# A change to a kernel

A Trainium2 kernel in raw Bass. Each change is traced through the code before it is run; then its result is given, and at the end why.

## The inputs

From the reference program:

~~~python
kernel_name = 'mk_gps_d1_gnn_r8_327e21'
~~~

The reference program's inputs, by name, type and shape:

~~~text
x: float32 [6250, 256]
src: int32 [100000]
dst: int32 [100000]
edge_type_3: int32 [100000]
node_type_4: int32 [6250]
L0_gnn_W_Q: float32 [3, 4, 8, 32, 32]
L0_gnn_W_K: float32 [3, 4, 8, 32, 32]
L0_gnn_W_V: float32 [3, 4, 8, 32, 32]
L0_gnn_W_E: float32 [3, 3, 8, 32, 32]
L0_gnn_mu: float32 [3, 8, 3]
L0_gnn_Wo: float32 [3, 256, 256]
L0_gnn_bo: float32 [3, 256]
L0_gnn_ln1_g: float32 [3, 256]
L0_gnn_ln1_b: float32 [3, 256]
L0_gnn_ln2_g: float32 [3, 256]
L0_gnn_ln2_b: float32 [3, 256]
L0_gnn_w1: float32 [3, 256, 1024]
L0_gnn_b1: float32 [3, 1024]
L0_gnn_w2: float32 [3, 1024, 256]
L0_gnn_b2: float32 [3, 256]
L0_gnn_out_g: float32 [256]
L0_gnn_out_b: float32 [256]
L0_mix_wq: float32 [256, 256]
L0_mix_wk: float32 [256, 256]
L0_mix_wv: float32 [256, 256]
L0_mix_wo: float32 [256, 256]
L0_mix_bo: float32 [256]
L0_mix_ln_k_g: float32 [64]
L0_mix_ln_k_b: float32 [64]
L0_mix_ln_v_g: float32 [64]
L0_mix_ln_v_b: float32 [64]
L0_ffn_Wr: float32 [256, 8]
L0_ffn_br: float32 [8]
L0_ffn_W1: float32 [8, 256, 256]
L0_ffn_b1: float32 [8, 256]
L0_ffn_g1: float32 [8, 256]
L0_ffn_be1: float32 [8, 256]
L0_ffn_m1: float32 [8, 256]
L0_ffn_v1: float32 [8, 256]
L0_ffn_W2: float32 [8, 256, 256]
L0_ffn_b2: float32 [8, 256]
L0_ffn_g2: float32 [8, 256]
L0_ffn_be2: float32 [8, 256]
L0_ffn_m2: float32 [8, 256]
L0_ffn_v2: float32 [8, 256]
L0_ffn_Wo: float32 [8, 256, 256]
L0_ffn_bo: float32 [8, 256]
~~~

## The kernel

This version passes the check below. Parts that the changes do not touch are left out, as marked.

~~~python
from contextlib import ExitStack, contextmanager
import numpy as np
import concourse.bass as bass
from concourse import mybir
ALU = mybir.AluOpType
ACT = mybir.ActivationFunctionType
F32 = mybir.dt.float32
BF16 = mybir.dt.bfloat16
I32 = mybir.dt.int32
AX = mybir.AxisListType.X
P = 128
N, E, D = 6250, 100000, 256
L, H, HD, TN, TE = 3, 8, 32, 4, 3
FF = 4 * D
NX, HE = 8, 256
MH, MD = 4, 64
CH = 512
NCH = -(-N // CH)
NB = CH // P
NP = NCH * CH
BLK = -(-N // P)
TILES = 784
EP = TILES * P
V = TILES + BLK - 1
VP = 104
VJ = V // VP
SC = 16
VK = V // SC
RW = D + H
# ... lines 30 to 37 stand in the diff
    return bass.ds(start, size)
@contextmanager
def stage(nc, name, names, pool_dmas=False):
    with ExitStack() as ctx:
        s = {n: ctx.enter_context(nc.semaphore(f"{name}_{n}")) for n in names.split()}
        with nc.Block() as block:
            yield block, s
        with nc.Block() as clear:
            if pool_dmas:
                @clear.gpsimd
                def _(pool):
                    pool.dma_reset()
                    for x in s.values():
                        pool.sem_clear(x)
            else:
                @clear.sync
                def _(sp):
                    for x in s.values():
                        sp.sem_clear(x)
class Arena:
    def __init__(self, tensor, words):
        self.tensor, self.words, self.at = tensor, words, 0
    def take(self, shape, dtype=F32, parts=P):
# ... lines 61 to 63 left out
        ap = self.tensor[0:parts, self.at:self.at + words]
        self.at += words
        assert self.at <= self.words, (self.at, self.words)
# ... lines 67 to 76 left out
def along(ap, axis, count):
    ap = ap.unsqueeze(axis)
# ... lines 79 to 81 left out
def build_constants(nc, k):
    with stage(nc, "const", "filled made ident") as (block, s):
# ... lines 84 to 106 left out
def build_visits(nc, k, src, dst, edge_type, node_type, dram):
# ... lines 108 to 120 left out
    with stage(nc, "tiles", "edges comb_last made comb_made reach stored_comb stored_reach types shifted typed") as (block, s):
        @block.sync
        def _(sp):
            for to, of in ((src_t, src), (dst_t, dst), (et_t, edge_type)):
                sp.dma_start(to[0:T, :], of.rearrange("(p f) -> p f", p=T)).then_inc(s["edges"], 16)
# ... lines 126 to 141 left out
        def _(dve):
            dve.wait_ge(s["edges"], 48)
# ... lines 144 to 153 left out
            dve.tensor_tensor(reach[0:T], blk_f[0:T], tile_no[0:T], ALU.add).then_inc(s["reach"], 1)
# ... lines 155 to 159 left out
    with stage(nc, "visits", "reach below count index got rel m1 m2 stored tile off turned copied last", True) as (block, s):
        @block.sync
        def _(sp):
# ... lines 163 to 167 left out
            for end in (0, 1 + V * P):
                sp.dma_start(dram.key[end:end + 1].unsqueeze(0), k.minus_col[1:2, 0:1]).then_inc(s["stored"], 16)
            with nc.allow_non_contiguous_dma(reason="once, a word per visit"):
                sp.dma_start(dram.blocks_i.rearrange("(j p) -> p j", p=VP), block_i[0:VP]).then_inc(s["stored"], 16)
# ... lines 172 to 174 left out
        def _(dve):
            dve.wait_ge(s["reach"], 16)
            for j in range(VJ):
# ... lines 178 to 182 left out
                dve.tensor_reduce(tile_of[0:VP, j:j + 1], below[0:VP], AX, ALU.add).then_inc(s["count"], 1)
            dve.wait_ge(s["count"], VJ)
            dve.tensor_copy(tile_idx[0:VP], tile_of[0:VP]).then_inc(s["index"], 1)
            dve.tensor_tensor(block_of[0:VP], visit_no[0:VP], tile_of[0:VP], ALU.subtract).then_inc(s["tile"], 1)
            dve.wait_ge(s["tile"], 1)
            dve.tensor_copy(block_i[0:VP], block_of[0:VP])
            dve.tensor_scalar(block_off[0:VP], block_of[0:VP], -float(P), None, ALU.mult).then_inc(s["off"], 1)
# ... lines 190 to 192 left out
            dve.tensor_tensor(keyrel[0:VP], dst_v, along(block_off[0:VP], 2, P), ALU.add).then_inc(s["rel"], 1)
# ... lines 194 to 197 left out
            dve.tensor_tensor(key[0:VP], dst_v, over[0:VP], ALU.add).then_inc(s["m2"], 1)
# ... lines 199 to 201 left out
            dve.tensor_tensor(key[0:VP], key[0:VP], over[0:VP], ALU.add).then_inc(s["last"], 1)
            for n, to in enumerate((k.idx_key, k.keycol)):
                for half in range(2):
                    dve.wait_ge(s["turned"], 2 * n + half + 1)
                    dve.tensor_copy(to[:, half * 4 * VP:(half + 1) * 4 * VP],
# ... lines 207 to 215 left out
        def _(pe):
            pe.wait_ge(s["got"], 16 * VJ)
            pe.wait_ge(s["rel"], 1)
            for n in range(2):
                for half in range(2):
                    for q in range(4):
                        j = half * 4 + q
                        of = got[0:VP, j, 0:P] if n == 0 else keyrel[0:VP, j, :]
                        t = pe.transpose(k.psum[:, 2 * n + half, q * VP:(q + 1) * VP], of, k.ident[0:VP, 0:VP])
                    t.then_inc(s["turned"], 1)
    a = Arena(k.arena, k.words)
    blocks_all = a.take([V])
    key_run = a.take([VK, P + 2])
# ... lines 229 to 239 stand in the diff
                             ).then_inc(s["keys"], 16)
# ... lines 241 to 246 stand in the diff
            by_quad = blocks_all[0:1, :].rearrange("p (n q) -> p n q", q=4)
# ... lines 248 to 258 stand in the diff
            dve.tensor_scalar(k.breaks[:, :, :], differ, -BIG, None, ALU.mult).then_inc(s["pen"], 1)
            dve.wait_ge(s["pen"], 1)
            for n in range(2):
                dve.tensor_reduce(edge[n], k.breaks[:, :, n:n + P], AX, ALU.min).then_inc(s["edges"], 1)
            for n in range(2):
                for half in range(2):
                    dve.wait_ge(s["turned"], 2 * n + half + 1)
                    dve.tensor_copy(k.edges[0:H, n].rearrange("p w v -> p v w")[:, half * H:(half + 1) * H],
                                    k.psum[0:H, 2 * n + half, 0:H * VK].rearrange("p (v w) -> p v w", v=H))
            dve.wait_ge(s["first"], 1)
            dve.tensor_copy(k.first_key[0:H, :], k.psum[0:H, 4, 0:VK])
        @block.tensor
        def _(pe):
            for n in range(2):
                pe.wait_ge(s["edges"], n + 1)
                for v in range(SC):
                    t = pe.matmul(k.psum[0:H, 2 * n + v // H, (v % H) * VK:(v % H + 1) * VK],
                                  k.ident[:, v * H:(v + 1) * H], edge[n], start=True, stop=True)
                    if v % H == H - 1:
                        t.then_inc(s["turned"], 1)
            pe.matmul(k.psum[0:H, 4, 0:VK], k.ones[0:1, 0:H], k.keycol[0:1, 0:V:SC], start=True, stop=True
                      ).then_inc(s["first"], 1)
# ... lines 281 to 291 left out
def norm_rows(dve, s, tag, n, x, out, moments, rstd, scale=None, shift=None):
    dve.wait_ge(s[f"{tag}_rstd"], n)
    for q in range(NB):
        ins = dve.tensor_scalar(out[:, q, :], x[:, q, :], moments[:, q, 0:1], rstd[:, q:q + 1],
                                ALU.subtract, ALU.mult)
    ins.then_inc(s[f"{tag}_unit"], 1)
    if scale is not None:
# ... lines 299 to 301 left out
        dve.tensor_tensor(out, out, along(shift, 1, NB), ALU.add).then_inc(s[f"{tag}_shifted"], 1)
# ... lines 303 to 305 left out
def inverse_root(pool, s, tag, n, moments, rstd, eps, minus_half):
    step = lambda name: s[f"{tag}_{name}"]
    pool.wait_ge(step("moments"), n)
    pool.tensor_tensor(rstd, moments[:, :, 1], eps, ALU.add).then_inc(step("eps"), 1)
# ... lines 310 to 323 left out
def build_input_norm(nc, k, x, dram):
    a = Arena(k.arena, k.words)
    rows = a.take([NP // P, D])
    unit, stats, moments, rstd = ([a.take(shape) for _ in range(2)] for shape in ([NB, D], [NB, 6], [NB, 2], [NB]))
    eps, minus_half = a.take([NB]), a.take([NB])
    with stage(nc, "innorm", "loaded stored0 stored1 consts passed " + norm_sems("ln")) as (block, s):
        s_stored = [s["stored0"], s["stored1"]]
        @block.sync
        def _(sp):
            sp.dma_start(rows, x.rearrange("(b p) d -> p b d", p=P)).then_inc(s["loaded"], 16)
# ... lines 334 to 341 left out
        def _(dve):
            def chunk(c):
                return rows[:, ds(c * NB, NB), :]
            def measure(c, b):
                norm_moments(dve, s, "ln", c + 1, chunk(c), stats[b], moments[b])
# ... lines 347 to 351 left out
            dve.wait_ge(s["loaded"], 16)
# ... lines 353 to 363 left out
def build_type_weights(nc, k, w, layer, weights):
# ... lines 365 to 370 left out
    with stage(nc, "typew", "loaded turned copied merged") as (block, s):
        @block.sync
        def _(sp):
            for t in range(TN):
                part = slice(t * HD, (t + 1) * HD)
                for of, to in ((w["W_Q"], weights[part, :, 0:HD]), (w["W_V"], weights[part, :, HD:2 * HD]),
                               (w["W_K"], wk[part])):
                    sp.dma_start(to, of[ds(layer, 1), t].rearrange("a h d e -> (a d) h e")).then_inc(s["loaded"], 16)
        @block.scalar
        def _(act):
            for e in range(TE):
                act.dma_start(we[:, :, e, :],
                              w["W_E"][ds(layer, 1), e].rearrange("a h d e -> (a d) h e")).then_inc(s["loaded"], 16)
            act.dma_start(mu, w["mu"][ds(layer, 1)].rearrange("a h t -> (a h t)").partition_broadcast(P)
                          ).then_inc(s["loaded"], 16)
        @block.tensor
        def _(pe):
            pe.wait_ge(s["loaded"], 16 * (3 * TN + TE + 1))
            for h in range(H):
                t = pe.transpose(k.psum[0:HD, h // 4, (h % 4) * P:(h % 4 + 1) * P], wk[:, h, :], k.ident[:, :])
            t.then_inc(s["turned"], 1)
# ... lines 392 to 397 left out
        def _(dve):
            dve.wait_ge(s["turned"], 1)
            dve.tensor_copy(wkT, k.psum[0:HD, 0:2, :].rearrange("p b (h n) -> p (b h) n", n=P)).then_inc(s["copied"], 1)
            dve.wait_ge(s["merged"], 1)
            dve.wait_ge(s["loaded"], 16 * (3 * TN + TE + 1))
# ... lines 403 to 407 left out
def build_rows(nc, k, weights, dram):
# ... lines 409 to 416 left out
    with stage(nc, "rows", names, True) as (block, s):
# ... lines 418 to 427 left out
        def _(sp):
            def step(n, b, i, one, two):
                sp.wait_ge(s["evac_lo"], n + 3)
                sp.wait_ge(s["evac_hi"], n + 3)
                rows = dram.rows[ds(n * P * TE, P * TE), :].rearrange("(p e) d -> p e d", e=TE)
                sp.dma_start(rows[:, :, 0:D], k_row[b].rearrange("p (e d) -> p e d", e=TE)).then_inc(s_k[b], 16)
                sp.dma_start(rows[:, :, D:KV], along(v_row[b], 1, TE)).then_inc(s_v[b], 16)
# ... lines 435 to 437 left out
            for b in range(2):
                sp.wait_ge(s_k[b], 16 * ((BLK + 1 - b) // 2))
                sp.wait_ge(s_v[b], 16 * ((BLK + 1 - b) // 2))
        @block.gpsimd
        def _(pool):
            def load(n, b):
                pool.dma_start(x[b], dram.state[ds(n * P, P), :]).then_inc(s_x[b], 16)
# ... lines 445 to 451 left out
            for b in range(2):
                pool.wait_ge(s_x[b], 16 * ((BLK + 1 - b) // 2))
        @block.vector
        def _(dve):
# ... lines 456 to 462 left out
            def step(n, b, i, one, two):
                if two:
                    dve.wait_ge(s["turned"], n + 1)
# ... lines 466 to 474 left out
        def _(act):
            def copy(n, b):
                act.wait_ge(s["turned"], n + 1)
                act.copy(placedT[b].rearrange("p h n -> p (h n)"),
                         k.psum[:, 0:2, :].rearrange("p a b -> p (a b)")).then_inc(s["copied"], 1)
            def step(n, b, i, one, two):
                if one:
                    act.wait_ge(s["multiplied"], n)
                    copy(n + 1, 1 - b)
# ... lines 484 to 486 left out
                move(act.copy, n, b, 0)
                move(act.copy, n, b, 2).then_inc(s["evac_lo"], 1)
            copy(0, 0)
            in_slots(act, BLK, step)
        @block.tensor
        def _(pe):
            def turn(n, b):
# ... lines 494 to 497 left out
                t.then_inc(s["turned"], 1)
            def step(n, b, i, one, two):
                pe.wait_ge(s["copied"], n + 1)
                if one:
# ... lines 502 to 509 left out
            in_slots(pe, BLK, step)
# ... lines 511 to 514 left out
def build_edges(nc, k, w, layer, dram):
    a = Arena(k.arena, k.words)
    ring = a.take([4 * RING, KV + H])
    cols = [a.take([4 * P], BF16) for _ in range(4)]
    away = [a.take([4 * P], BF16) for _ in range(2)]
    pick_t = [a.take([4, P]) for _ in range(2)]
    pick = [a.take([4, P]) for _ in range(2)]
    scores = [a.take([P]) for _ in range(2)]
    floor, both, ahead, most, less = a.take([P]), a.take([2 * P]), a.take([P]), a.take([P]), a.take([P])
    ends, heads, enter = a.take([2, SC]), a.take([2, SC]), a.take([2])
# ... lines 525 to 531 stand in the diff
    def keys(n):
# ... lines 533 to 541 stand in the diff
        " ".join([f"kv{j}" for j in range(RING)] + [f"cols{j}" for j in range(4)])
    with stage(nc, "edges", names, True) as (block, s):
        s_kv, s_cols = [s[f"kv{j}"] for j in range(RING)], [s[f"cols{j}"] for j in range(4)]
        @block.sync
        def _(sp):
            def load_cols(n):
                if n >= 4:
                    sp.wait_ge(s["pick_t"], n - 3)
                sp.dma_start(cols[n % 4], dram.keyrow[4 * n:4 * n + 4, :].rearrange("v s -> (v s)")
# ... lines 551 to 554 left out
            lay = ds(layer, 1)
            for n, to in vec.items():
                sp.dma_start(to, w[n][lay, :].rearrange("a d -> (a d)").partition_broadcast(P)).then_inc(s["weights_in"], 16)
# ... lines 558 to 562 left out
            for n in range(4, NQ):
# ... lines 564 to 566 left out
        def _(pool):
            for n in range(NQ):
                if n >= RING:
                    pool.wait_ge(s["summed"], 2 * (n - RING) + 2)
                for q in range(4):
                    m = 4 * n + q
                    pool.indirect_dma_start(
                        out=slots(n)[:, q, 0:KV], out_offset=None, in_=dram.rows,
                        in_offset=bass.IndirectOffsetOnAxis(ap=k.idx_key[:, m:m + 1], axis=0)
# ... lines 576 to 598 stand in the diff
                    act.activation(decay[0:H], gap[0:H], ACT.Exp, scale=-1.0).then_inc(s["decay"], 1)
                act.wait_ge(s["less"], c + 1)
                first = 4 * c % RING
                split = min(4, RING - first)
                for lo, hi in ((0, split), (split, 4)):
                    if lo < hi:
                        at = 4 * ((first + lo) % RING)
                        ins = act.activation(ring[:, at:at + 4 * (hi - lo), KV:KV + H],
                                             less[:, lo * 4 * H:hi * 4 * H].rearrange("p (v h) -> p v h", h=H),
# ... lines 608 to 623 stand in the diff
                for q in range(4):
# ... lines 625 to 647 stand in the diff
                    pe.wait_ge(s["floored"], c)
                pe.transpose(k.psum[:, MISC, turned_at:turned_at + P], scores[c % 2], k.ident[:, :]).then_inc(s["turned"], 1)
            def to_heads(c):
                pe.wait_ge(s["spread"], c + 1)
                if c:
                    pe.wait_ge(s["chained"], 2 * c)
                pe.matmul(k.psum[0:H, MISC, ends_at:ends_at + 2 * SC], k.sel[:, :], ends.rearrange("p a v -> p (a v)"),
                          start=True, stop=True).then_inc(s["chain_in"], 1)
            def to_visits(c):
                pe.wait_ge(s["chained"], 2 * c + 2)
                if c:
                    pe.wait_ge(s["masked"], c)
                pe.matmul(k.psum[:, MISC, heads_at:heads_at + SC], k.sel_back[0:H, :], k.forward[0:H, SC * c:SC * c + SC],
                          start=True, stop=True)
                pe.matmul(k.psum[:, MISC, heads_at + SC:heads_at + 2 * SC], k.sel_back[0:H, :],
                          backward[c % 2][0:H, 1:SC + 1], start=True, stop=True).then_inc(s["handed"], 1)
            def turn_most(c):
                pe.wait_ge(s["most"], c + 1)
                if c:
                    pe.wait_ge(s["less"], c)
                pe.transpose(k.psum[:, MISC, most_at:most_at + P], most, k.ident[:, :]).then_inc(s["most_t"], 1)
            def make_factor(c):
                pe.wait_ge(s["diag"], c)
                if c >= 2:
                    pe.wait_ge(s["rescaled"], c - 1)
                pe.matmul(k.psum[:, MISC, factor_at:factor_at + H], hot[0:H], diag[0:H], start=True, stop=False)
# ... lines 674 to 695 stand in the diff
                if n >= 2:
                    dve.wait_ge(s["summed"], 2 * (n - 2) + 2)
                dve.tensor_tensor(pick[n % 2], along(k.iota_row[:, :], 1, 4),
                                  along(k.keycol[:, 4 * n:4 * n + 4], 2, P), ALU.is_equal).then_inc(s["picked"], 1)
            def multiply(n):
                dve.wait_ge(s["expanded"], n + 1)
                dve.wait_ge(s_kv[n % RING], 64 * (n // RING + 1))
                b = 2 * (n % 2)
                dve.tensor_tensor(keys(n), k.psum[:, b:b + 2, :].rearrange("p b (q d) -> p (b q) d", d=D), keys(n),
                                  ALU.mult).then_inc(s["multiplied"], 1)
            def reduce(n):
                dve.wait_ge(s["multiplied"], n + 1)
                at = (n % 4) * 4 * H
                dve.tensor_reduce(scores[n // 4 % 2][:, at:at + 4 * H].rearrange("p (q h) -> p q h", h=H),
                                  keys(n).rearrange("p q (h d) -> p q h d", h=H), AX, ALU.add).then_inc(s["reduced"], 1)
            def weigh(p):
                n = p // 2
                if p % 8 == 0:
                    dve.wait_ge(s["weights"], n // 4 + 1)
                rows = pair_of(p)[:, :, D:KV].rearrange("p q (h d) -> p q h d", h=H)
                dve.tensor_tensor(rows, rows, along(pair_of(p)[:, :, KV:KV + H], 3, HD), ALU.mult).then_inc(s["weighed"], 1)
            def add(p, block):
                dve.wait_ge(s["summed"], p + 1)
                if p:
                    dve.wait_ge(s["carried"], p)
                    dve.wait_ge(s["added"], p)
                if p % 8 == 0 and p:
                    dve.wait_ge(s["rescaled"], p // 8)
                row = k.sums[:, ds(block, 1), :].rearrange("p a n -> p (a n)")
                dve.scalar_tensor_tensor(row, row, k.started[:, p:p + 1], k.psum[:, A_BANK + p % 2, 0:RW],
                                         ALU.mult, ALU.add).then_inc(s["added"], 1)
            def rescale(c, block):
                dve.wait_ge(s["factor"], c)
                dve.wait_ge(s["carried"], 8 * c)
                dve.wait_ge(s["added"], 8 * c)
                row = k.sums[:, ds(block, 1), 0:D].rearrange("p a (h d) -> p (a h) d", h=H)
                dve.tensor_tensor(row, row, along(k.psum[:, MISC, factor_at:factor_at + H], 2, HD), ALU.mult)
                row = k.sums[:, ds(block, 1), D:RW].rearrange("p a h -> p (a h)")
                dve.tensor_tensor(row, row, k.psum[:, MISC, factor_at:factor_at + H], ALU.mult).then_inc(s["rescaled"], 1)
            def put_floor(c):
                dve.wait_ge(s["turned"], c + 1)
                dve.tensor_scalar(floor, k.psum[:, MISC, turned_at:turned_at + P], -1.0e9, None,
                                  ALU.max).then_inc(s["floored"], 1)
            def scan_tiles(c):
                dve.wait_ge(s["floored"], c + 1)
                dve.tensor_tensor_scan(both[:, 0:P], k.breaks[:, c, 0:P], floor, -BIG,
                                       ALU.add, ALU.max).then_inc(s["scanned"], 1)
                dve.tensor_tensor_scan(both[:, P:2 * P][:, ::-1], k.breaks[:, c, 1:P + 1][:, ::-1], floor[:, ::-1], -BIG,
                                       ALU.add, ALU.max).then_inc(s["scanned"], 1)
# ... lines 745 to 750 left out
            def chain(c):
                dve.wait_ge(s["chain_in"], c + 1)
                if c:
                    dve.wait_ge(s["chained"], 2 * c)
                dve.tensor_tensor_scan(k.forward[0:H, SC * c + 1:SC * c + SC + 1], k.edges[0:H, 0, c, :],
                                       k.psum[0:H, MISC, ends_at:ends_at + SC], k.forward[0:H, SC * c:SC * c + 1],
                                       ALU.add, ALU.max).then_inc(s["chained"], 1)
                if c >= 2:
                    dve.wait_ge(s["handed"], c - 1)
                dve.tensor_tensor_scan(backward[c % 2][0:H, 0:SC][:, ::-1], k.edges[0:H, 1, c, :][:, ::-1],
                                       k.psum[0:H, MISC, ends_at + SC:ends_at + 2 * SC][:, ::-1], -BIG,
                                       ALU.add, ALU.max).then_inc(s["chained"], 1)
            def mask_heads(c):
                dve.wait_ge(s["handed"], c + 1)
                dve.tensor_tensor(heads, along(k.own[:, :], 1, 2),
                                  k.psum[:, MISC, heads_at:heads_at + 2 * SC].rearrange("p (a v) -> p a v", a=2),
                                  ALU.mult).then_inc(s["masked"], 1)
            def enter_visits(c):
                dve.wait_ge(s["masked"], c + 1)
                dve.tensor_reduce(enter, heads, AX, ALU.add).then_inc(s["entered"], 1)
            def scan_forward(c):
                dve.wait_ge(s["entered"], c + 1)
                dve.tensor_tensor_scan(ahead, k.breaks[:, c, 0:P], floor, enter[:, 0:1],
                                       ALU.add, ALU.max).then_inc(s["forward"], 1)
            def scan_backward(c):
# ... lines 776 to 778 left out
                dve.tensor_tensor_scan(most[:, ::-1], k.breaks[:, c, 1:P + 1][:, ::-1], ahead[:, ::-1], enter[:, 1:2],
                                       ALU.add, ALU.max).then_inc(s["most"], 1)
            def subtract(c):
                dve.wait_ge(s["most_t"], c + 1)
                if c:
                    dve.wait_ge(s["weights"], c)
                dve.tensor_tensor(less, k.psum[:, MISC, most_at:most_at + P], scores[c % 2],
                                  ALU.subtract).then_inc(s["less"], 1)
            def measure_gap(c):
# ... lines 788 to 790 left out
                dve.scalar_tensor_tensor(gap[0:H], most[0:H, 0:1], k.forward[0:H, SC * c:SC * c + 1], k.breaks[0:H, c, 0:1],
                                         ALU.subtract, ALU.subtract).then_inc(s["gap"], 1)
# ... lines 793 to 797 left out
                                  ALU.not_equal).then_inc(s["hot"], 1)
            def make_diag(c):
                dve.wait_ge(s["decay"], c)
                if c >= 2:
                    dve.wait_ge(s["factor"], c - 1)
                dve.wait_ge(s["hot"], 2 * c)
                dve.tensor_scalar(diag[0:H], k.ident[0:H, 0:H], decay[0:H, 0:1], None, ALU.mult).then_inc(s["diag"], 1)
            dve.memset(k.sums[:, 0:2, :], 0.0).then_inc(s["cleared"], 1)
            dve.memset(k.forward[0:H, 0:1], -BIG).then_inc(s["cleared"], 1)
# ... lines 807 to 855 stand in the diff
    pass
class Dram:
    pass
def setup(nc, ctx):
    k, dram = Kept(), Dram()
    def sb(name, shape, dtype=F32):
        return ctx.enter_context(nc.sbuf_tensor(name, shape, dtype))
    k.ident = sb("ident", [P, P])
    k.iota_row = sb("iota_row", [P, P])
    k.minus_col = sb("minus_col", [P, 1])
    k.ones = sb("ones", [P, H])
    k.zeros = sb("zeros", [P, RW], BF16)
    k.own = sb("own", [P, SC])
    k.sel = sb("sel", [P, H])
    k.sel_back = sb("sel_back", [H, P])
    k.first_key = sb("first_key", [H, VK])
# ... lines 872 to 878 stand in the diff
    k.forward = sb("forward", [H, V + 1])
    k.table = sb("table", [P, NCH * NB, RW])
    k.sums, k.queries = k.table[:, :, :], k.table[:, 2:, 0:D]
    k.tail_words = 6160
    k.tail = sb("tail", [P, k.tail_words])
    k.words = 24000
    k.arena = ctx.enter_context(nc.sbuf_tensor("arena", [P, k.words], F32))
    k.psum = ctx.enter_context(nc.psum_tensor("psum", [P, 8, 512], F32))
    def dr(name, shape, dtype=F32):
        return nc.dram_tensor(f"scratch_{name}", shape, dtype, kind="Internal").ap()
    dram.comb = dr("comb", (TILES, 2 * P))
    dram.reach = dr("reach", (TILES,))
    dram.keyrow = dr("keyrow", (V, P), BF16)
    dram.key = dr("key", (V * P + 2,))
    dram.blocks_i = dr("blocks_i", (V,), I32)
    dram.blocks_f = dr("blocks_f", (V,))
    dram.state = dr("state", (NP, D))
    dram.xn = dr("xn", (NP, D))
    dram.rows = dr("rows", (BLK * P * TE, KV))
    return k, dram
def transpose_chunk(pe, k, banks, rows, blocks=NB):
    for f in range(2):
        for q in range(blocks):
            t = pe.transpose(k.psum[:, banks + f, q * P:(q + 1) * P], rows[:, q, f * P:(f + 1) * P], k.ident[:, :])
    return t
def two_banks(k, bank):
    return k.psum[:, bank:bank + 2, :].rearrange("p a (b d) -> p (a b) d", d=D)
def copy_turned(act, k, bank, to):
    return act.copy(to.rearrange("p f n -> p (f n)"), k.psum[:, bank:bank + 2, :].rearrange("p a n -> p (a n)"))
def build_layer_tail(nc, k, dram):
    a = b = Arena(k.arena, k.words)
    sums = k.sums
# ... lines 911 to 920 left out
    with stage(nc, "tail", "consts state total inverse mean turned1 copied1 "
# ... lines 922 to 954 left out
        def _(dve):
            def average(c):
                rows = sums[:, ds(c * NB, NB), 0:D].rearrange("p q (h d) -> p q h d", h=H)
                dve.wait_ge(s["mean"], c)
                dve.tensor_scalar(total, sums[:, ds(c * NB, NB), D:RW], 1e-10, None, ALU.add).then_inc(s["total"], 1)
# ... lines 960 to 965 left out
            def first_norm(c):
                dve.wait_ge(s["attended"], c + 1)
                dve.wait_ge(s["state"], 16 * c + 16)
                dve.tensor_tensor(y, two_banks(k, 2), state, ALU.add).then_inc(s["added1"], 1)
                dve.wait_ge(s["added1"], c + 1)
                dve.tensor_tensor(y, y, along(vec["bo"], 1, NB), ALU.add).then_inc(s["biased1"], 1)
# ... lines 972 to 974 left out
            def residual(c):
                dve.wait_ge(s["ln1_shifted"], c + 1)
                dve.tensor_tensor(rest, unit, along(vec["b2"], 1, NB), ALU.add).then_inc(s["rest"], 1)
            def layers(c, one, two):
# ... lines 979 to 984 left out
                dve.tensor_tensor(y2, two_banks(k, 4), rest, ALU.add).then_inc(s["added2"], 1)
# ... lines 986 to 996 left out
        def _(pe):
# ... lines 998 to 1011 left out
            def first(c, j):
# ... lines 1013 to 1065 left out
def build_linear_attention(nc, k, w, mixed, experts, dram):
# ... lines 1067 to 1072 left out
    rows, rowsT = [a.take([D]) for _ in range(2)], a.take([2, P])
    kvs, square = [a.take([2 * MH, MD]) for _ in range(2)], a.take([2 * MH, MD])
    sums, mean, var, rstd = (a.take([2 * MH]) for _ in range(4))
    eps, minus_half, mask = a.take([2 * MH]), a.take([2 * MH]), a.take([BLK])
    zeros, paired, first = a.take([P]), a.take([2, P]), a.take([2, D])
    with stage(nc, "mixkv", "weights experts turned copied loaded0 loaded1 xturned xcopied projected summed mean centred squared "
# ... lines 1079 to 1081 left out
        def _(sp):
            for to, n in ((wq, "wq"), (wk, "wk"), (wv, "wv"), (wo, "wo")):
                sp.dma_start(to, w[n].rearrange("(f p) n -> p f n", p=P)).then_inc(s["weights"], 16)
            for to, n in zip(g, ("ln_k_g", "ln_k_b", "ln_v_g", "ln_v_b")):
                sp.dma_start(to, w[n].partition_broadcast(P)).then_inc(s["weights"], 16)
            def load(n, b):
                sp.dma_start(rows[b], dram.xn[ds(n * P, P), :]).then_inc(s_loaded[b], 16)
# ... lines 1089 to 1094 left out
            for to, n in zip(experts_at, ("W1", "W2", "Wo")):
                sp.dma_start(to, experts[n].rearrange("e (f p) n -> p (e f) n", p=P)).then_inc(s["experts"], 16)
# ... lines 1097 to 1099 left out
        def _(pool):
# ... lines 1101 to 1104 left out
            pool.affine_select(out=mask, in_=mask, compare_op=ALU.is_ge, fill=0.0, base=N - 1,
                               pattern=[[-P, BLK]], channel_multiplier=-1).then_inc(s["mask"], 1)
            with pool.Fori(0, BLK) as b:
                pool.wait_ge(s["var"], b + 1)
                pool.tensor_tensor(rstd, var, eps, ALU.add).then_inc(s["eps"], 1)
# ... lines 1110 to 1112 left out
        def _(pe):
# ... lines 1114 to 1119 left out
            t.then_inc(s["turned"], 1)
# ... lines 1121 to 1148 left out
        def _(act):
            act.wait_ge(s["turned"], 1)
# ... lines 1151 to 1153 left out
            act.copy(woT, k.psum[:, 2, :].rearrange("p (f n) -> p f n", f=2)).then_inc(s["copied"], 1)
            def copy(n):
                act.wait_ge(s["xturned"], n + 1)
                act.wait_ge(s["projected"], n)
                act.copy(rowsT.rearrange("p f n -> p (f n)"), k.psum[:, 3, 0:2 * P]).then_inc(s["xcopied"], 1)
# ... lines 1159 to 1172 left out
        def _(dve):
            dve.memset(zeros, 0.0).then_inc(s["zeroed"], 1)
# ... lines 1175 to 1178 left out
            def centre(n, b):
# ... lines 1180 to 1182 left out
                dve.tensor_reduce(sums, out, AX, ALU.add).then_inc(s["summed"], 1)
                dve.wait_ge(s["summed"], n + 1)
                dve.tensor_scalar(mean, sums, 1.0 / MD, None, ALU.mult).then_inc(s["mean"], 1)
# ... lines 1186 to 1188 left out
                dve.tensor_tensor(kvs[b], out, along(mean, 2, MD), ALU.subtract).then_inc(s["centred"], 1)
            def variance(n):
                dve.wait_ge(s["squared"], n + 1)
                dve.tensor_reduce(sums, square, AX, ALU.add).then_inc(s["spread"], 1)
                dve.wait_ge(s["spread"], n + 1)
                dve.tensor_scalar(var, sums, 1.0 / MD, None, ALU.mult).then_inc(s["var"], 1)
# ... lines 1195 to 1244 left out
def build_experts(nc, k, w, x, mixed, mix_bo, gnn_g, gnn_b, out_dram, dram):
# ... lines 1246 to 1298 left out
    with stage(nc, "experts", "x xn state turned copied mixed summed1 summed2 summed3 turned2 copied2 routed lbias most less exp "
# ... lines 1300 to 1328 left out
        def _(pe):
# ... lines 1330 to 1351 left out
            def first(c, e):
# ... lines 1353 to 1402 left out
        def _(act):
# ... lines 1404 to 1418 left out
            def first(c, e):
# ... lines 1420 to 1448 left out
        def _(dve):
# ... lines 1450 to 1469 left out
            def weigh(c):
                dve.wait_ge(s["routed"], c + 1)
                dve.tensor_tensor(logits, k.psum[:, 6, 0:NB * NX].rearrange("p (q e) -> p q e", q=NB),
                                  along(br, 1, NB), ALU.add).then_inc(s["lbias"], 1)
                dve.wait_ge(s["lbias"], c + 1)
                dve.tensor_reduce(most, logits, AX, ALU.max).then_inc(s["most"], 1)
                dve.wait_ge(s["most"], c + 1)
                dve.tensor_tensor(logits, logits, along(most, 2, NX), ALU.subtract).then_inc(s["less"], 1)
                dve.wait_ge(s["exp"], c + 1)
                dve.tensor_reduce(gsum, logits, AX, ALU.add).then_inc(s["gsum"], 1)
                dve.wait_ge(s["gsum"], c + 1)
                dve.reciprocal(ginv, gsum).then_inc(s["ginv"], 1)
# ... lines 1482 to 1509 left out
        k, dram = setup(nc, ctx)
# ... lines 1511 to 1530 left out
_PADDED = {"x": (NP, 0), "node_type_4": (NP, 0), "src": (EP, 0), "edge_type_3": (EP, 0), "dst": (EP, BLK * P - 1)}
def kernel(**inputs):
# ... lines 1533 to 1536 left out
    for name in _NAMES:
        a = np.ascontiguousarray(inputs[name])
        if name in _PADDED:
            rows, fill = _PADDED[name]
# ... lines 1541 to 1547 left out
~~~

## The check

Each version is built for the chip and then run in the instruction-level simulator with its race detector on. The run must end, and the outputs must be finite and agree with the reference within bounds. A version can fail by a data race, a semaphore race, a deadlock, NaN or inf, wrong values, a read of memory that it has not written, or a refusal by the build. The simulator fills memory that was never written with NaN and refuses most reads of bytes that still belong to an earlier tile.

## Change 1, to the kernel above

~~~diff
--- before.py
+++ after.py
@@ -30,8 +30,10 @@
 KV = 2 * D
 NQ = V // 4
 RING = 9
-LAG = 6
+LAG = 7
+ROWS = NQ + LAG + 1
 BIG = 1.0e30
+A_BANK, B_BANK, MISC = 4, 6, 7
 assert VJ * VP == V and SC * VK == V and NQ * 4 == V and SC == 16 and TILES % 112 == 0 and EP >= E
 TJ = TILES // 112
 def ds(start, size):
@@ -229,11 +231,12 @@
     differ = a.take([VK, P + 1], BF16)
     edge = [a.take([VK]) for _ in range(2)]
     step_f = a.take([NQ, 2])
-    with stage(nc, "runs", "blocks keys differ pen edges turned steps banks rows first loaded") as (block, s):
+    with stage(nc, "runs", "cleared blocks keys differ pen edges turned steps banks rows first loaded") as (block, s):
         @block.sync
         def _(sp):
             sp.dma_start(blocks_all, dram.blocks_f.partition_broadcast(P)).then_inc(s["blocks"], 16)
-            sp.dma_start(k.visit_row[0:1, :, 0:4], dram.blocks_i.rearrange("(n q) -> n q", q=4).unsqueeze(0)
+            sp.wait_ge(s["cleared"], 1)
+            sp.dma_start(k.visit_row[0:1, 0:NQ, 0:4], dram.blocks_i.rearrange("(n q) -> n q", q=4).unsqueeze(0)
                          ).then_inc(s["loaded"], 16)
             for v in range(SC):
                 sp.dma_start(key_run[v * H:(v + 1) * H], spread(dram.key, v * P, [0, H], [SC * P, VK], [1, P + 2])
@@ -241,6 +244,7 @@
             sp.wait_ge(s["loaded"], 16)
         @block.vector
         def _(dve):
+            dve.memset(k.visit_row[0:1, :, :], A_BANK).then_inc(s["cleared"], 1)
             dve.wait_ge(s["blocks"], 16)
             dve.memset(k.started[:, 0:1], 0.0)
             dve.tensor_tensor(k.started[:, 1:V // 2], blocks_all[:, 2:V:2], blocks_all[:, 1:V - 1:2], ALU.is_equal)
@@ -248,11 +252,12 @@
             dve.tensor_tensor(step_f[0:1], by_quad[:, :, 1:4:2], by_quad[:, :, 0:4:2], ALU.subtract).then_inc(s["steps"], 1)
             dve.wait_ge(s["steps"], 1)
             for pair in range(2):
-                dve.tensor_scalar(step_f[0:1, :, pair], step_f[0:1, :, pair], float(2 - pair), float(4 + pair),
+                dve.tensor_scalar(step_f[0:1, :, pair], step_f[0:1, :, pair], float(B_BANK - A_BANK - pair),
+                                  float(A_BANK + pair),
                                   ALU.mult, ALU.add).then_inc(s["banks"], 1)
             dve.wait_ge(s["banks"], 2)
             dve.wait_ge(s["loaded"], 16)
-            dve.tensor_copy(k.visit_row[0:1, :, 4:6], step_f[0:1])
+            dve.tensor_copy(k.visit_row[0:1, LAG + 1:, 4:6], step_f[0:1])
             dve.wait_ge(s["keys"], 16 * SC)
             dve.tensor_tensor(differ, key_run[:, :, 0:P + 1], key_run[:, :, 1:P + 2], ALU.not_equal).then_inc(s["differ"], 1)
             dve.wait_ge(s["differ"], 1)
@@ -525,7 +530,6 @@
     backward = [a.take([SC + 1]) for _ in range(2)]
     gap, decay, diag = a.take([1]), a.take([1]), a.take([H])
     hot, cold = a.take([P]), a.take([P])
-    A_BANK, B_BANK, MISC = 4, 6, 7
     turned_at, ends_at, heads_at, most_at, factor_at = 0, P, P + 32, P + 64, 2 * P + 64
     def slots(n):
         return ring[:, 4 * (n % RING):4 * (n % RING) + 4, :]
@@ -533,9 +537,10 @@
         return slots(n)[:, :, 0:D]
     def pair_of(p):
         return slots(p // 2)[:, 2 * (p % 2):2 * (p % 2) + 2, :]
-    def loaded(engine, n, places, low=0, high=BLK - 1):
+    def loaded(engine, n, places):
         return nc.values_load_multi_w_load_instructions(
-            k.visit_row[0:1, n, places], engines=(engine,), min_val=low, max_val=high)[1]
+            k.visit_row[0:1, n, places], engines=(engine,), min_val=0, max_val=BLK - 1,
+            skip_runtime_bounds_check_because="a visit's block is its number less its tile's, 0 to BLK - 1")[1]
     names = "away pick_t expanded multiplied reduced weighed picked summed added carried cleared weights_in " \
         "turned floored scanned spread chain_in chained handed masked entered forward most most_t less weights " \
         "gap decay hot diag factor rescaled " + \
@@ -576,23 +581,21 @@
                     ).then_inc(s_kv[n % RING], 16)
         @block.scalar
         def _(act):
-            def choose_t(n):
+            def measure(n):
                 act.wait_ge(s_cols[n % 4], 16 * (n // 4 + 1))
                 if n >= 2:
                     act.wait_ge(s["pick_t"], n - 1)
                 act.activation(away[n % 2], cols[n % 4], ACT.Abs, bias=k.minus_col[:, 0:1]).then_inc(s["away"], 1)
+            def choose_t(n):
                 act.wait_ge(s["away"], n + 1)
                 if n >= 2:
                     act.wait_ge(s["expanded"], n - 1)
                 act.activation(pick_t[n % 2].rearrange("p v s -> p (v s)"), away[n % 2], ACT.Relu,
                                bias=k.ones[:, 0:1], scale=-1.0).then_inc(s["pick_t"], 1)
-            def carry(n):
-                blocks = loaded(mybir.EngineType.Activation, n, slice(0, 4, 2))
-                for pair in range(2):
-                    p = 2 * n + pair
-                    act.wait_ge(s["summed"], p + 1)
-                    act.copy(k.sums[:, 1:, :][:, ds(blocks[pair], 1), :].rearrange("p a n -> p (a n)"),
-                             k.psum[:, B_BANK, 0:RW]).then_inc(s["carried"], 1)
+            def carry(p, block):
+                act.wait_ge(s["summed"], p + 1)
+                act.copy(k.sums[:, 1:, :][:, ds(block, 1), :].rearrange("p a n -> p (a n)"),
+                         k.psum[:, B_BANK, 0:RW]).then_inc(s["carried"], 1)
             def exponents(c):
                 if c:
                     act.wait_ge(s["gap"], c)
@@ -608,16 +611,22 @@
                                              ACT.Exp, scale=-1.0)
                 ins.then_inc(s["weights"], 1)
             for n in range(-2, NQ + LAG):
-                if n >= 6 and (n - 6) % 4 == 0 and (n - 6) // 4 < VK:
-                    exponents((n - 6) // 4)
+                old, c = n - LAG, (n - 6) // 4
+                if n + 2 < NQ:
+                    measure(n + 2)
+                if n >= 6 and (n - 6) % 4 == 0 and c < VK:
+                    exponents(c)
+                if old >= 0:
+                    carry(2 * old, blocks[0])
                 if n + 2 < NQ:
                     choose_t(n + 2)
-                if 0 <= n - LAG < NQ:
-                    carry(n - LAG)
+                if old >= 0:
+                    carry(2 * old + 1, blocks[1])
+                if 0 <= old + 1 < NQ:
+                    blocks = loaded(mybir.EngineType.Activation, old + 1, slice(0, 4, 2))
         @block.tensor
         def _(pe):
-            def expand(n):
-                blocks = loaded(mybir.EngineType.PE, n, slice(0, 4))
+            def expand(n, blocks):
                 pe.wait_ge(s["pick_t"], n + 1)
                 if n >= 2:
                     pe.wait_ge(s["multiplied"], n - 1)
@@ -625,23 +634,22 @@
                     t = pe.matmul(k.psum[:, 2 * (n % 2) + q // 2, (q % 2) * D:(q % 2 + 1) * D], pick_t[n % 2][:, q, :],
                                   k.queries[:, ds(blocks[q], 1), :].rearrange("p a d -> p (a d)"), start=True, stop=True)
                 t.then_inc(s["expanded"], 1)
-            def gather_up(n):
-                banks = loaded(mybir.EngineType.PE, n, slice(4, 6), A_BANK, B_BANK)
-                pe.wait_ge(s["picked"], n + 1)
-                for pair in range(2):
-                    p = 2 * n + pair
-                    pe.wait_ge(s["weighed"], p + 1)
-                    if p >= 2:
-                        pe.wait_ge(s["added"], p - 1)
-                    rows = pair_of(p)[:, :, D:KV + H]
-                    pe.matmul(k.psum[:, A_BANK + pair, 0:RW], pick[n % 2][:, 2 * pair, :],
-                              rows[:, 0], start=True, stop=True)
-                    if p:
-                        pe.wait_ge(s["carried"], p)
-                    pe.matmul(k.psum[:, B_BANK, 0:RW], k.zeros[0:1, 0:P], k.zeros[0:1, :], start=True, stop=True)
-                    pe.matmul(k.psum[:, ds(banks[pair], 1), 0:RW].rearrange("p a n -> p (a n)"),
-                              pick[n % 2][:, 2 * pair + 1, :], rows[:, 1],
-                              start=False, stop=True, skip_group_check=True).then_inc(s["summed"], 1)
+            def gather_up(p, bank):
+                n, pair = divmod(p, 2)
+                bank = nc.s_assert_within(bank, A_BANK, B_BANK, skip_runtime_bounds_check_because="written as one of "
+                                          "A_BANK, A_BANK + 1 and B_BANK")
+                if pair == 0:
+                    pe.wait_ge(s["picked"], n + 1)
+                pe.wait_ge(s["weighed"], p + 1)
+                if p >= 2:
+                    pe.wait_ge(s["added"], p - 1)
+                rows = slots(n)[:, 2 * pair:2 * pair + 2, D:KV + H]
+                pe.matmul(k.psum[:, A_BANK + pair, 0:RW], pick[n % 2][:, 2 * pair, :], rows[:, 0], start=True, stop=True)
+                if p:
+                    pe.wait_ge(s["carried"], p)
+                pe.matmul(k.psum[:, B_BANK, 0:RW], k.zeros[0:1, 0:P], k.zeros[0:1, :], start=True, stop=True)
+                pe.matmul(k.psum[:, ds(bank, 1), 0:RW].rearrange("p a n -> p (a n)"), pick[n % 2][:, 2 * pair + 1, :],
+                          rows[:, 1], start=False, stop=True, skip_group_check=True).then_inc(s["summed"], 1)
             def turn_scores(c):
                 pe.wait_ge(s["reduced"], 4 * c + 4)
                 if c:
@@ -674,22 +682,29 @@
                 pe.matmul(k.psum[:, MISC, factor_at:factor_at + H], cold[0:H], k.ident[0:H, 0:H],
                           start=False, stop=True).then_inc(s["factor"], 1)
             pe.wait_ge(s["cleared"], 1)
+            row = loaded(mybir.EngineType.PE, 0, slice(0, 6))
             for n in range(-1, NQ + LAG):
+                old = n - LAG
+                c, at = divmod(n - 3, 4)
+                has = 0 <= c < VK
+                if old >= 0:
+                    gather_up(2 * old, row[4])
+                if has and at == 2:
+                    to_visits(c)
+                if old >= 0:
+                    gather_up(2 * old + 1, row[5])
                 if n + 1 < NQ:
-                    expand(n + 1)
-                c, at = divmod(n - 3, 4)
-                if at == 0 and 0 <= c < VK:
+                    expand(n + 1, row)
+                if n + 2 < ROWS:
+                    row = loaded(mybir.EngineType.PE, n + 2, slice(0, 6))
+                if has and at == 0:
                     turn_scores(c)
-                if at == 1 and 0 <= c < VK:
+                if has and at == 1:
                     to_heads(c)
-                if at == 2 and 0 <= c < VK:
+                if has and at == 2:
                     turn_most(c)
-                if at == 3 and 1 <= c < VK:
+                if has and at == 3 and c:
                     make_factor(c)
-                if 0 <= n - LAG < NQ:
-                    gather_up(n - LAG)
-                if at == 1 and 0 <= c < VK:
-                    to_visits(c)
         @block.vector
         def _(dve):
             def choose(n):
@@ -807,49 +822,50 @@
             for b in backward:
                 dve.memset(b[0:H, SC:SC + 1], -BIG).then_inc(s["cleared"], 1)
             dve.wait_ge(s["cleared"], 4)
-            for n in range(NQ + LAG + 1):
-                old = n - LAG - 1
+            for n in range(NQ + LAG):
+                old = n - LAG
                 c, at = divmod(n, 4)
                 c -= 1
                 has = 0 <= c < VK
-                if 0 <= old < NQ:
-                    blocks = loaded(mybir.EngineType.DVE, old, slice(0, 4, 2))
-                    if old % 4 == 0 and old:
-                        rescale(old // 4, blocks[0])
-                    add(2 * old, blocks[0])
+                if old >= 0:
+                    weigh(2 * old)
+                    weigh(2 * old + 1)
                 if has and at == 0:
                     put_floor(c)
                 if has and at == 1:
-                    mask_heads(c)
+                    chain(c)
+                if has and at == 2:
+                    subtract(c)
                 if n < NQ:
                     multiply(n)
+                if old >= 0:
+                    blocks = loaded(mybir.EngineType.DVE, old, slice(0, 4, 2))
                 if has and at == 0:
                     scan_tiles(c)
                 if has and at == 1:
-                    enter_visits(c)
+                    mask_heads(c)
                 if has and at == 2 and c:
                     make_diag(c)
-                if 0 <= old < NQ:
-                    add(2 * old + 1, blocks[1])
-                if has and at == 1:
-                    scan_forward(c)
                 if n < NQ:
                     reduce(n)
                 if has and at == 0:
                     spread_ends(c)
                 if has and at == 1:
+                    enter_visits(c)
+                if old >= 0:
+                    if old % 4 == 0 and old:
+                        rescale(old // 4, blocks[0])
+                    add(2 * old, blocks[0])
+                if has and at == 1:
+                    scan_forward(c)
+                if 0 <= old + 1 < NQ:
+                    choose(old + 1)
+                if has and at == 1:
                     scan_backward(c)
-                if 0 <= n - LAG < NQ:
-                    weigh(2 * (n - LAG))
-                    weigh(2 * (n - LAG) + 1)
-                if has and at == 0:
-                    chain(c)
+                if old >= 0:
+                    add(2 * old + 1, blocks[1])
                 if has and at == 1 and c:
                     measure_gap(c)
-                if 0 <= n - LAG + 1 < NQ:
-                    choose(n - LAG + 1)
-                if has and at == 1:
-                    subtract(c)
             dve.wait_ge(s["carried"], V // 2)
             dve.memset(k.sums[:, BLK:, :], 0.0)
 class Kept:
@@ -872,7 +888,7 @@
     k.idx_key = sb("idx_key", [P, V], I32)
     k.keycol = sb("keycol", [P, V])
     k.started = sb("started", [P, V // 2])
-    k.visit_row = sb("visit_row", [1, NQ, 6], I32)
+    k.visit_row = sb("visit_row", [1, ROWS, 6], I32)
     k.onehot = sb("onehot", [P, NCH * NB, TN])
     k.breaks = sb("breaks", [P, VK, P + 1], BF16)
     k.edges = sb("edges", [H, 2, VK, SC], BF16)
~~~

### Trace

1. The diff, hunk by hunk.
   - Constants: LAG 6→7, `ROWS = NQ + LAG + 1`, and the bank names become global (A_BANK 4, B_BANK 6, MISC 7).
   - `runs` stage: new semaphore `cleared`, a memset of `visit_row`, the DMA into rows 0:NQ, and bank words moved to rows LAG+1 on.
   - `loaded`: one range, 0 to BLK-1, with the runtime check skipped.
   - ACT: `choose_t` split into `measure` and `choose_t`; `carry` per pair, with its block loaded an iteration earlier.
   - PE: one six-word row per iteration; `gather_up` per pair and first in the iteration; `to_visits` moved between the two halves.
   - DVE: loop reordered. `weigh` goes first, `chain` and `subtract` one iteration later, `rescale` and `add` after `reduce`.
   - `visit_row` grows to [1, ROWS, 6].

2. Sizes. TILES=784, BLK=49, V=832, NQ=208, VK=52, ROWS=216. Printed SBUF bytes per partition: arena 96000, tail 24640, table 52·264·4=54912, breaks 13416, edges 3328, forward 3332, idx_key 3328, keycol 3328, started 1664, visit_row 216·24=5184, onehot 624, ident and iota_row 1024, the seven small ones 1380. The sum is 212160 against about 208 KiB. Slot rounding adds roughly 150 bytes, so the 192 bytes of growth fit narrowly.

3. Are all words of `visit_row` written? `dve.memset(k.visit_row[0:1, :, :], A_BANK)` covers all 216 rows. SP waits `cleared` 1 before the DMA, and DVE waits `loaded` 16 before the copy into rows 8..215, which is 208 rows like `step_f`. The two extra column sets keep the value 4, which is inside 0..48. The chain memset → DMA → copy is ordered. Bank scale: pair 0 gives 2·step+4, pair 1 gives 1·step+5, the same 4/5/6 as before.

4. PE row index. Row 0 is loaded before the loop; trip n=-1 runs `expand(0,row)` and then loads row 1. At trip n the row is n+1. At n=7, old=0, the row is 8 = LAG+1, where quad 0's banks lie. At n=214, old=207, the row is 215, the last. `n + 2 < ROWS` stops the loading there. `s_assert_within` narrows the bank to 4..6. Closed.

5. ACT block index. At n=6, old+1=0 loads quad 0's blocks; n=7 uses them. At n=214, old=207 uses what n=213 loaded. `measure(m)` waits `pick_t` m-1 before overwriting away[m%2], whose reader is choose_t(m-2). Closed.

6. Deadlock? Take c=1. `turn_scores(1)` is at PE n=7, needing reduced 8 (DVE n=7). DVE n=8 runs put_floor, scan_tiles, spread_ends; PE n=8 runs to_heads. DVE n=9 runs chain, then mask_heads waits handed 2. PE n=9 first does gather_up(4) (old=2), needing weighed 5 (start of DVE n=9), added 3 (DVE n=8) and carried 4 (ACT n=8), then to_visits. multiply(9) needs expand(9), which is PE n=8. turn_most(1) at PE n=9 needs scan_backward at DVE n=9. subtract(1) is DVE n=10, exponents(1) is ACT n=10, weigh(8) is DVE n=11. make_diag(1) at DVE n=10 needs `decay`, issued before the wait on `less`. make_factor(1) is PE n=10, rescale(1) DVE n=11. No cycle in the printed waits.

7. Ring. Pool refills slot n%9 after summed 2(n-9)+2. gather_up(n-9) runs at PE trip n-2, before multiply(n) needs the data. exponents(c) at ACT 4c+6 writes weight columns last read by quads up to 4c-6; ACT has already waited the summed count of quad 4c-2 in its previous carry. Closed by `act.wait_ge(s["summed"], p + 1)`.

8. Table slots. carry writes slot block+1, while `queries` begins at slot 2, so later expands read slot block+2 or higher. A larger LAG only widens this. The A banks are protected by `pe.wait_ge(s["added"], p - 1)`, B by `carried` p. Banks 0-3 are protected by `multiplied` n-1.

9. MISC is one bank, number 7, shared by five regions: turned 0..127, ends 128.., heads 160.., most 192.., factor 320..327. The Trainium skill's PSUM page states that TensorE writing while VectorE reads one bank × quadrant collides even at disjoint columns. So is every PE write of bank 7 ordered against every DVE read of it?
   - to_heads(c) waits `spread` c+1, after put_floor's read.
   - to_visits(c) waits `chained` 2c+2, after both chain reads.
   - turn_most(c) waits `most` c+1, after mask_heads.
   - make_factor(c) waits `diag` c; make_diag follows subtract(c) in DVE trip 4c+6.
   
   These close.

10. The remaining pair is rescale(c) reading `k.psum[:, MISC, factor_at:factor_at + H]` and turn_scores(c+1) writing `k.psum[:, MISC, turned_at:turned_at + P]`. Take c=1.
    - rescale(1) has old=4, so DVE n=11. The new order there is weigh(8), weigh(9), multiply(11), block load, `reduce(n)`, then `rescale(old // 4, blocks[0])`.
    - turn_scores(2) has PE n=11 (n-3=8). Its waits are `reduced` 12, met by reduce(11), and `floored` 2, met at DVE n=8.
    
    rescale(1) comes after reduce(11), so the `reduced` wait does not cover it.

11. Does another PE wait in trip 11 cover it? gather_up(8) waits picked 5, weighed 9, added 7, carried 8. gather_up(9) waits weighed 10, added 8, carried 9. added 8 is add(7), DVE n=10. carried 9 is ACT's carry(8), which waits only summed 9. expand(12) waits pick_t 13 and multiplied 11. None follows rescale(1); `rescaled` is waited on PE only by make_factor, for c>=2, at a later trip.

12. Does a wait on the DVE side order them the other way? rescale(1) waits factor 1, carried 8, added 8, all met by trip 10. Nothing waits for `turned` 3 until put_floor(2) at DVE n=12. So both are released by the end of reduce(11): PE by its semaphore, DVE by program order.

13. In the earlier order rescale stood at the head of DVE trip n=4c+7, before reduce(4c+7). The `reduced` wait in turn_scores then put PE's write behind the read; the move below `reduce(n)` drops that order. rescale's first read covers all 128 partitions, as does the transpose, so all quadrants are shared. The bytes themselves are disjoint, so values would agree if only bytes were compared.

14. Weighing. Index shifts, the added memset, space and waits for progress all close. The one open place is bank 7 between rescale(c) and turn_scores(c+1), first at trip 11, repeated for each later c with a successor. The hardware rule makes it a collision of PE write with DVE read, and both start from the same event. The forecast is a PSUM bank conflict; the doubt is whether the check judges disjoint columns of one bank.

Verdict before the run: it fails with a data race (chance of passing: 36 in 100).

### Result

The version failed with a data race.

~~~text
PsumBankConflict: PSUM bank conflict (core 0): PE WRITE(psum) and the earlier DVE READ(psum) both use PSUM bank 7, partitions 0-31, and nothing orders them: the earlier instruction is DVE instruction #499 and engine PE is only synchronized with DVE instructions through #497.
Prior Instruction I-28241 : DVE TensorTensor out=[dt.float32@table_set:R[DVE_tmp_28246][[13728, 128], [1, 8]]] in=[dt.float32@table_set:R[DVE_tmp_28246][[13728, 128], [1, 8]], dt.float32@psum_set+3904:[[4096, 128], [1, 8]]] op=AluOpType.mult  update:S[edges_rescaled]++1
Current Instruction I-12031 :  PE Matmult wait:S[edges_floored]>=2 out=[dt.float32@psum_set+3584:[[4096, 128], [1, 128]]] in=[dt.float32@ident_set:[[128, 128], [1, 128]], dt.float32@arena_set+22304:[[24000, 128], [1, 128]]] start_tensor_calc=True stop_tensor_calc=True is_transpose=True tile_size=(128, 128) tile_position=(0, 0)  update:S[edges_turned]++1
~~~

## Trying a fix

Steps 10 to 13 already found this. DVE #499 is the second `rescale(1)` read, at psum+3904 (bank 7, offset 320); PE's transpose at psum+3584 is `turn_scores(2)`, showing floored 2. PE knows DVE only through #497, the `reduced` increment. A repair can make `turn_scores` wait for `rescaled`.

~~~diff
--- before.py
+++ after.py
@@ -653,4 +653,6 @@
             def turn_scores(c):
                 pe.wait_ge(s["reduced"], 4 * c + 4)
+                if c >= 2:
+                    pe.wait_ge(s["rescaled"], c - 1)
                 if c:
                     pe.wait_ge(s["floored"], c)
~~~

`turn_scores(c)` now follows both reads of `rescale(c - 1)`. No cycle arises: at c=2, `rescale(1)` needs factor 1, carried 8 and added 8, all from trip 10, and PE trip 11 has already issued `expand(12)`. At c=51 the count 50 is reached in DVE trip 207. The other bank 7 pairs have waits. What remains is a fault hidden behind this one, in buffers whose waits stand in left-out lines, or wrong values. Chance of passing: 85 in 100.

The patched version passed the check.

The run confirms that one PE wait on `rescaled` clears the report; the patched version was not run on a chip. It cures the fault: `turn_scores(c + 1)` again follows `rescale(c)`, as it did before the change. It also makes the same wait in `make_factor` redundant. Naming DVE #497 as the `reduced` increment is an inference: the message gives no semaphore for it. No other printed place needs mending.

## Why change 1 failed

The deciding rule is on the Trainium skill's PSUM page: a TensorE write and a VectorE read of one bank and quadrant collide when they happen at the same time, even at disjoint columns. Before the change, `rescale` ran ahead of `reduce(n)`, so the `reduced` wait protected the read too. By that page a chip would be harmed if the two overlap in time (not run): error 1004, and colliding reads mostly return wrong data.

The trace in hindsight. The forecast was right. Steps 10 to 13 decided it, down to the pair, the trip and the lost order.

Step 2 is false in "onehot 624": TN is 4, so 52·4·4 = 832. The sum is 212368, not 212160, leaving about 450 bytes under about 212,800. Its "roughly 150 bytes" of rounding is a guess.

Step 14 says too much in "both start from the same event", and so does step 12 in "both are released by the end of reduce(11)": before `turn_scores(2)`, PE also waits in trip 11 for carried 9 from ACT, in `gather_up(9)`. The missing order stands.

The first result settles the doubt in step 14: the checker does object to disjoint columns of one bank. The patched version passed, so no second fault that the check can see was hidden behind this one.

To carry over. When an instruction that reads PSUM is moved past the one whose semaphore releases a TensorE write, check every region of that bank: a write at other columns of a quadrant that the read touches must still be ordered against the moved read, here by a wait on a semaphore that the read's own instruction raises.
